# A change to a kernel

A Trainium2 kernel in raw Bass. Each change is traced through the code before it is run; then its result is given, and at the end why.

## The inputs

The reference program's inputs, by name, type and shape:

~~~text
x: float32 [8, 512, 1024]
ctx_512: float32 [8, 512, 256]
L0_ffn_select_weight: float32 [8, 1024, 8]
L0_ffn_select_mean_diff: float32 [8, 1024]
L0_ffn_imp_center: float32 [8]
L0_ffn_imp_slope: float32 [8]
L0_ffn_lora_update: float32 [8, 1024, 8]
L0_ffn_lora_degen: float32 [8, 1024, 8]
L0_ffn_bias_w: float32 [8, 1024]
L0_ffn_debias_w: float32 [8, 1024]
~~~

## The kernel

This version passes the check below. Parts that the changes do not touch are left out, as marked.

~~~python
import concourse.bass as bass
from concourse import mybir
from contextlib import ExitStack
def xattn_ffn(nc: bass.Bass, x, ctx_in, sel_w, sel_mu, imp_center, imp_slope, lora_up, lora_dn,
              bias_w, debias_w, out):
    f32, f16 = mybir.dt.float32, mybir.dt.float16
    ALU = mybir.AluOpType
    ACT = mybir.ActivationFunctionType
    AX = mybir.AxisListType
    P = 128
    B, S, E = x.shape
    CE = ctx_in.shape[2]
    D = 32
    KV = CE // D
    G = E // D // KV
    ST = S // P
    CB = CE // P
    NX, _, NS = sel_w.shape
    EC = E // P
    UNITS = B * KV
    TILES = B * ST
    EPS = 1e-5
    UP = 16.0
    EXP_SCALE = 1.0 / (UP * UP * D ** 0.5)
    SHIFT_UNIT = 4096.0
    NP3 = 3 * D
    STACK = NP3 + 1
    NE = NX * NS
    WC = 2 * NE + NX
    ONE_ROW = 96
    assert NE + NX <= ONE_ROW and G * D == P and S == 512 and NE + NX <= P
    q_scr = nc.dram_tensor("q_split", [B, 2, KV, P, S], f16, kind="Internal").ap()
    k_scr = nc.dram_tensor("k_split", [B, 2, CB, P, S], f16, kind="Internal").ap()
    o_scr = nc.dram_tensor("x_attended", [B, S, G, KV, D], f32, kind="Internal").ap()
    def wait(eng, sem, count):
        if not isinstance(count, int) or count > 0:
            eng.wait_ge(sem, count)
    with ExitStack() as keep:
        sem = lambda name: keep.enter_context(nc.semaphore(name))
        ident = keep.enter_context(nc.sbuf_tensor("ident", [P, P], f32))
        ones = keep.enter_context(nc.sbuf_tensor("ones", [P, P], f32))
        power = keep.enter_context(nc.sbuf_tensor("power", [P, 1], f32))
        consts_set, ident_set = sem("consts_set"), sem("ident_set")
        SLOTS = 4
        q_stack = keep.enter_context(nc.sbuf_tensor("q_stack", [STACK, SLOTS, G, S], f16))
        k_stack = keep.enter_context(nc.sbuf_tensor("k_stack", [STACK, SLOTS, S], f16))
        high_mem = keep.enter_context(nc.sbuf_tensor("high_mem", [P, SLOTS * S], f32))
        highs = high_mem[:].bitcast(f16).rearrange("p (k l s) -> p k l s", k=2, l=SLOTS)
        q_high, k_high = highs[:, 0], highs[:, 1]
        s_in = [sem(f"s_in{i}") for i in range(SLOTS)]
        m_in = [sem(f"m_in{i}") for i in range(SLOTS)]
        rows_set = sem("rows_set")
        def load_unit(sp, u):
# ... lines 54 to 61 stand in the diff
            for row, part in enumerate((0, 1, 0)):
                sp.dma_start(k_stack[row * D:(row + 1) * D, slot], k_scr[b, part, c, rows]).then_inc(s_in[slot], 16)
        GROUPS, EARLY = 4, 2
        xa_early = [keep.enter_context(nc.sbuf_tensor(f"xa{i}", [P, ST, E], f32)) for i in range(EARLY)]
        t_in = [sem(f"t_in{i}") for i in range(GROUPS * ST)]
        a_tiles = o_scr.rearrange("b (t p) g h d -> (b t) p (g h d)", p=P)
        kb = lambda name, shape: keep.enter_context(nc.sbuf_tensor(name, shape, f32))
        sel_sb = kb("sel_sb", [P, NX, EC, NS])
        upd_sb = kb("upd_sb", [P, NX, EC, NS])
        deg_sb = kb("deg_sb", [P, NX, EC, NS])
        deg_cols = kb("deg_cols", [P, EC, NE])
        mu_sb = kb("mu_sb", [P, NX, EC])
        deb_sb = kb("deb_sb", [P, NX, EC])
        w_all = kb("w_all", [P, EC, WC])
# ... lines 76 to 83 stand in the diff
        rank = kb("rank", [P, NX])
        w_in, b_in, zeroed, prep, folded = sem("w_in"), sem("b_in"), sem("zeroed"), sem("prep"), sem("folded")
        down_turned, down_copied, cst_done = sem("down_turned"), sem("down_copied"), sem("cst_done")
        with ExitStack() as own:
            sb = lambda name, shape, dt: own.enter_context(nc.sbuf_tensor(name, shape, dt))
            BANKS, SUMS = 3, 3
            row_max = sb("row_max", [P, 2, G * ST], f32)
            shift = sb("shift", [G * ST, 2, P], f16)
            v_in = sb("v_in", [P, 2, ST, D], f32)
            probs = sb("probs", [P, 2, ST, G, S], f32)
            sums = sb("sums", [P, SUMS, G, S], f32)
            den_t = sb("den_t", [P, S], f32)
            inv = sb("inv", [P, 2, S // D], f32)
            o_t = sb("o_t", [P, 2, S], f32)
            HALF = KV // 2
# ... lines 99 to 106 stand in the diff
            rstd = sb("rstd", [P, 2], f32)
            neg_mean = sb("neg_mean1", [P, 2], f32)
            psum = own.enter_context(nc.psum_tensor("psum", [P, 8, S], f32))
            s_ps, st_ps, o_ps = psum[:, 0:G], psum[:, G:G + BANKS], psum[:, G + BANKS]
            tail_mem = probs[:].rearrange("p s t g c -> p s (t g c)")
            as_tiles = lambda v: v.rearrange("p (t e) -> p t e", e=E)
            xa = xa_early + [as_tiles(tail_mem[:, s, 0:ST * E]) for s in range(2)]
            x_out = as_tiles(tail_mem[:, 1, ST * E:2 * ST * E])
            mixT = tail_mem[:, 0, ST * E:ST * E + ST * P].rearrange("p (t m) -> p t m", t=ST)
            y = as_tiles(prod_mem[:])
            yT = high_mem[:].rearrange("p (t c m) -> p t c m", t=2, m=P)
            stats3 = sb("stats3", [P, 2, 2, 6], f32)
# ... lines 119 to 124 left out
            rows = upd_sb[:].rearrange("p n c s -> p (n c s)")[:, 0:12 * ST * NX].rearrange(
                "p (j t n) -> p j t n", j=12, t=ST)
            y_sq = sb("y_sq", [P, 2, ST], f32)
            top = sb("top", [P, 2, ST], f32)
            z_e = sb("z_e", [P, ST, NX], f32)
            x_scale = sb("x_scale", [P, GROUPS, ST], f32)
            skip_part = sb("skip_part", [P, ST], f32)
            shift_in = [sem("shift_in0"), sem("shift_in1")]
            v_sem = [sem("v_in0"), sem("v_in1")]
            a_out = [sem("a_out0"), sem("a_out1")]
            xo_in, o_scaled = [sem("xo_in0"), sem("xo_in1")], sem("o_scaled")
            max_scored, reduced, max_turned = sem("max_scored"), sem("reduced"), sem("max_turned")
# ... lines 137 to 142 stand in the diff
            turned, high_done, low_done = sem("turned"), sem("high_done"), sem("low_done")
            split_out = sem("split_out")
            o_taken, den_taken, inv_made, o_made = sem("o_taken"), sem("den_taken"), sem("inv_made"), sem("o_made")
            t_out = [sem(f"t_out{i}") for i in range(ST)]
            ln_chain, gate_chain = sem("ln_chain"), sem("gate_chain")
            var_ready3, rstd_done3, y_done = sem("var_ready3"), sem("rstd_done3"), sem("y_done")
            y_turned, yT_done, z_done = sem("y_turned"), sem("yT_done"), sem("z_done")
            z_read, e_ready, e_done, mix_done = sem("z_read"), sem("e_ready"), sem("e_done"), sem("mix_done")
            mix_turned, mixT_done, r_done, final = sem("mix_turned"), sem("mixT_done"), sem("r_done"), sem("final")
            block = own.enter_context(nc.Block())
            NSC = ST * G
# ... lines 154 to 159 stand in the diff
            whole = lambda n: FIRST <= n < TILES
# ... lines 161 to 166 stand in the diff
                    scores = [("score", u, n) for n in range(BEGIN[u % 2][t], BEGIN[u % 2][t + 1])] if live(u) else []
                    half = MIDST[u % 2][t] - BEGIN[u % 2][t]
                    if u % 2 == 1 and t < PIECES and whole(tile_of(u)):
                        filled.append(("part", tile_of(u), t))
                    filled += scores[:half]
                    if t == 2 and live(u + 1):
                        filled.append(("max", u + 1, 0))
                    filled += scores[half:]
                    if t == (ST - 1 if u % 2 == 1 else 2) and live(u - 1):
# ... lines 176 to 191 left out
            pair = lambda first: psum[:, first:first + 2].rearrange("p a s -> p (a s)")
            r_ps = pair(G + BANKS - 1)
            LAST_R = 6
# ... lines 195 to 200 stand in the diff
            o_tiles = out.rearrange("b (t p) e -> (b t) p e", p=P)
            @block.gpsimd
            def _(pool):
# ... lines 204 to 210 left out
                def inverse_root(n):
                    k = n % 2
                    wait(pool, var_ready, n + 1)
                    wait(pool, xn_done, n - 1)
                    pool.tensor_tensor(rstd[:, k:k + 1], var_eps[:, k:k + 1], power[:], ALU.pow
                                       ).then_inc(rstd_done, 1)
# ... lines 217 to 223 stand in the diff
                pool.memset(mix[:], 0.0).then_inc(zeroed, 1)
                for n in range(NX):
                    pool.memset(rank[:, n:n + 1], float(NX - n)).then_inc(zeroed, 1)
# ... lines 227 to 234 stand in the diff
                    wait(pool, o_taken, u + 1)
                    turned_rows = o_t[:, u % 2].rearrange("p (a d) -> p a d", d=D)
                    pool.tensor_tensor(turned_rows, turned_rows,
                                       inv[:, u % 2].unsqueeze(2).to_broadcast([P, S // D, D]),
                                       ALU.mult).then_inc(o_scaled, 1)
                    wait(pool, xo_in[half], 16 * G * HALF * (u // KV + 1))
                    wait(pool, o_scaled, u + 1)
                    pool.tensor_tensor(o_all[:, half, :, h, :], o_all[:, half, :, h, :], turned_rows,
                                       ALU.add).then_inc(o_made, 1)
                def row_root(q, k, t):
# ... lines 245 to 252 left out
                    pool.tensor_scalar(neg_mr[:, k, t:t + 1], mv3[:, k, t, 0:1], rstd3[:, k, t:t + 1], -1.0,
                                       ALU.mult, ALU.mult).then_inc(rstd_done3, 1)
                for u in range(-AHEAD, UNITS + 2):
                    if u == UNITS + 1:
                        row_root(1, 1, 0)
                    if live(u - 1):
                        wait(pool, exped, NSC * u)
                        wait(pool, den_done, u - 1)
                        pool.tensor_tensor(sums[:, (2 * u - 1) % SUMS], probs[:, (u - 1) % 2, 2],
                                           probs[:, (u - 1) % 2, 3], ALU.add).then_inc(back_done, 1)
                    if live(u - 2):
                        normalise(u - 2)
                    if u % 2 == 1 and whole(tile_of(u) + 1):
                        inverse_root(tile_of(u) + 1)
# ... lines 267 to 269 left out
                    if live(u):
                        wait(pool, exped, NSC * u + NSC // 2)
                        wait(pool, den_done, u - 1)
                        pool.tensor_tensor(sums[:, 2 * u % SUMS], probs[:, u % 2, 0], probs[:, u % 2, 1],
                                           ALU.add).then_inc(front_done, 1)
                for n in range(ST + 1, TILES):
                    row_root(n // ST, n // ST % GROUPS, n % ST)
            @block.sync
# ... lines 278 to 294 stand in the diff
                                 shift[:, u % 2, :]).then_inc(shift_in[u % 2], 16)
                def load_v(u):
                    wait(sp, pv_done, ST * (u - 1))
                    sp.dma_start(v_in[:, u % 2], ctx_in[u // KV, :, u % KV * D:(u % KV + 1) * D]
                                 .rearrange("(t p) d -> p t d", p=P)).then_inc(v_sem[u % 2], 16)
                def store_half(u):
                    b, half = u // KV, u // HALF % 2
                    wait(sp, o_made, u + 1)
                    for g in range(G):
                        sp.dma_start(o_scr[b, :, g, half * HALF:(half + 1) * HALF, :]
                                     .rearrange("(a c) h d -> c a (h d)", c=D),
                                     o_all[g * D:(g + 1) * D, half].rearrange("c a h d -> c a (h d)")
                                     ).then_inc(a_out[half], 16)
                def load_addend(j, g):
                    b, half = j // 2, j % 2
                    wait(sp, a_out[half], 64 * b)
                    for h in range(HALF):
# ... lines 312 to 336 stand in the diff
                        store_split(n - 1)
# ... lines 338 to 346 stand in the diff
                        store_half(u - 3)
# ... lines 348 to 354 stand in the diff
                        for half in range(2):
                            sp.wait_ge(a_out[half], 64 * EARLY)
                        sp.wait_ge(low_done, PIECES * TILES)
                    if UNITS - KV <= u < UNITS:
                        n = u - (UNITS - KV)
                        sp.dma_start(xa_early[n // ST][:, n % ST, :], a_tiles[n]).then_inc(t_in[n], 16)
# ... lines 361 to 385 left out
                steps(sp, body)
                for t in range(ST):
                    sp.wait_ge(t_out[t], 16 * B)
# ... lines 389 to 396 stand in the diff
                        last = pe.matmul(s_ps[:, g, :], q_high[rows, u % SLOTS, t * P:(t + 1) * P],
                                         k_high[rows, u % SLOTS, :], start=True, stop=True)
                    last.then_inc(max_scored, 1)
                def bank_free(*use):
# ... lines 401 to 405 left out
                    if what == "den":
                        pe.wait_ge(den_taken, u + 1)
                    if what == "part":
# ... lines 409 to 421 stand in the diff
                    if begin == 0:
                        wait(pe, s_in[u % SLOTS], 96 * (u // SLOTS + 1))
                        wait(pe, shift_in[u % 2], 16 * (u // 2 + 1))
                    for n in range(begin, end):
                        t, g = n // G, n % G
                        bank_free("score", u, n)
                        for row in range(0, P, D):
                            last = pe.matmul(st_ps[row:row + D, bank_of["score", u, n], :],
                                             k_stack[:, u % SLOTS, t * P + row:t * P + row + D],
                                             q_stack[:, u % SLOTS, g, :], start=True, stop=True)
                        last.then_inc(scored, 1)
                def gather(u, t):
# ... lines 434 to 438 left out
                    wait(pe, exped, NSC * u + G * (t + 1))
                    for g in range(G):
                        last = pe.matmul(o_ps[g * D:(g + 1) * D, :], v_in[:, u % 2, t, :],
                                         probs[:, u % 2, t, g, :], start=(t == 0), stop=(t == ST - 1))
                    last.then_inc(pv_done, 1)
# ... lines 444 to 450 left out
                def last_denominators(u):
                    wait(pe, back_done, u + 1)
                    for g in range(G):
                        last = pe.matmul(st_ps[g * D:(g + 1) * D, bank_of["den", u, 0], :], ones[:, 0:D],
                                         sums[:, (2 * u + 1) % SUMS, g, :], start=False, stop=True)
                    last.then_inc(den_done, 1)
                def turn_max(u):
                    wait(pe, reduced, ST * (u + 1))
                    bank_free("max", u, 0)
                    pe.transpose(st_ps[0:G * ST, bank_of["max", u, 0], 0:P], row_max[:, u % 2, :], ident[:]).then_inc(max_turned, 1)
                def turn_down(half):
                    pe.wait_ge(prep, 1)
                    wait(pe, down_copied, half)
                    for i in range(4):
                        last = pe.transpose(o_ps[0:NE, i * P:(i + 1) * P], deg_cols[:, 4 * half + i, :], ident[:])
                    last.then_inc(down_turned, 1)
                def fold_constants():
                    pe.wait_ge(prep, 5)
                    pe.wait_ge(b_in, 48)
                    pe.wait_ge(down_copied, 2)
                    pe.matmul(o_ps[:, 0:WC + 2 * NX], ones[:], c_part[:], start=True, stop=True
                              ).then_inc(folded, 1)
                pe.wait_ge(consts_set, 3)
                for n in range(FIRST):
                    for i in range(PIECES):
                        turn_part(n, i)
                pe.wait_ge(rows_set, 1)
                for u in range(-AHEAD, UNITS + 2):
# ... lines 479 to 494 stand in the diff
                            if live(u - 1):
                                gather(u - 1, ST - 1)
                        elif live(u):
                            gather(u, t - 1)
                        if t == 2 and live(u + 1):
                            turn_max(u + 1)
                        if live(u):
                            score_keys(u, MIDST[u % 2][t], BEGIN[u % 2][t + 1])
                        if t == (ST - 1 if u % 2 == 1 else 2) and live(u - 1) and live(u):
                            first_denominators(u - 1)
                def turn(q, t):
# ... lines 506 to 510 left out
                    for c in range(EC):
                        last = pe.transpose(y_ps[:, t % 2, c, :], y[:, t % 2, c:E:EC], ident[:])
                    last.then_inc(y_turned, 1)
                def project(q, t):
# ... lines 515 to 521 left out
                    for c in range(EC):
                        last = pe.matmul(z_ps[:, t % 2, 0:WC], yT[:, t % 2, c, :], w_all[:, c, :],
                                         start=(c == 0), stop=(c == EC - 1))
                    last.then_inc(z_done, 1)
                def turn_mix(q):
# ... lines 527 to 531 left out
                    for t in range(ST):
                        last = pe.transpose(mix_ps[:, t, :], mix[:, t, :], ident[:])
                    last.then_inc(mix_turned, 1)
                def result(q, t):
                    n = ST * q + t
                    wait(pe, mixT_done, q + 1)
                    if n - 1 in SPREAD and n - 3 not in SPREAD:
                        wait(pe, yT_done, ST * B + n - (ST * B - LAST_R) - 2)
                    else:
                        wait(pe, final, previous(n) + 1)
                    for half in range(2):
                        last = pe.matmul(result_bank(n)[:, half * 512:(half + 1) * 512], mixT[:, t, :],
                                         down[:, half * 512:(half + 1) * 512], start=True, stop=True)
                    last.then_inc(r_done, 1)
# ... lines 546 to 581 left out
            def _(act):
                def copy_down(half):
                    act.wait_ge(down_turned, half + 1)
                    act.activation(down[0:NE, :].rearrange("m (p c) -> m c p", c=EC)[:, 4 * half:4 * half + 4, :],
                                   o_ps[0:NE].rearrange("m (c p) -> m c p", p=P), ACT.Copy
                                   ).then_inc(down_copied, 1)
                def copy_constants():
                    act.wait_ge(folded, 1)
                    act.activation(cst[:], o_ps[:, 0:WC + 2 * NX], ACT.Copy).then_inc(cst_done, 1)
                    act.wait_ge(cst_done, 1)
                    act.activation(neg_slope[:], cst[:, WC + NX:], ACT.Copy, scale=-1.0).then_inc(cst_done, 1)
                def make_shift(u):
                    wait(act, max_turned, u + 1)
                    wait(act, shift_in[u % 2], 16 * (u // 2))
                    act.activation(shift[:, u % 2, :], st_ps[0:G * ST, bank_of["max", u, 0], 0:P], ACT.Copy,
                                   scale=-1.0 / SHIFT_UNIT).then_inc(shift_made, 1)
# ... lines 598 to 604 stand in the diff
                    wait(act, rstd_done, n + 1)
                    act.activation(xn[:, n % 2], xn[:, n % 2], ACT.Copy, scale=rstd[:, n % 2:n % 2 + 1]
                                   ).then_inc(xn_done, 1)
# ... lines 608 to 634 stand in the diff
                                   xa[k][:, t, :].rearrange("p (g h d) -> p h g d", h=KV, g=G),
                                   ACT.Identity, scale=rstd3[:, k, t:t + 1], bias=neg_mr[:, k, t:t + 1]).then_inc(y_done, 1)
                for u in range(-AHEAD, UNITS):
                    tile = tile_of(u)
                    def centring_pass():
                        if u % 2 == 0 and whole(tile):
                            scale_centred(tile)
                        if u % 2 == 1 and whole(tile + 1):
                            centre(tile + 1)
# ... lines 644 to 652 stand in the diff
                        if live(u):
                            s = u % 2
                            for n in range(BEGIN[u % 2][t], BEGIN[u % 2][t + 1]):
                                keys, g = n // G, n % G
# ... lines 657 to 659 left out
                                if n == MIDST[u % 2][2] and live(u + 1):
# ... lines 661 to 664 left out
                                act.activation(probs[:, s, keys, g, :], st_ps[:, bank_of["score", u, n], :], ACT.Exp,
                                               scale=EXP_SCALE).then_inc(exped, 1)
# ... lines 667 to 708 left out
                        normalise(q + 1, after, 3)
                        copy_yT(q + 1, 2)
# ... lines 711 to 736 stand in the diff
                    wait(dve, max_scored, ST * u + t + 1)
                    dve.reduce_max(row_max[:, u % 2, t:G * ST:ST], s_ps[:], AX.X).then_inc(reduced, 1)
# ... lines 739 to 746 left out
                def invert(u):
                    wait(dve, den_taken, u + 1)
                    wait(dve, o_made, u - 1)
                    dve.reciprocal(inv[:, u % 2, :], den_t[:, 0:S:D]).then_inc(inv_made, 1)
                def moments(n):
# ... lines 752 to 761 stand in the diff
                    dve.bn_aggr(mv[:, n % 2], stats[:, n % 2]).then_inc(mv_done, 1)
                def guard(n):
                    k = n % 2
                    dve.wait_ge(mv_done, n + 1)
                    dve.tensor_scalar(neg_mean[:, k:k + 1], mv[:, k, 0:1], -1.0, None, ALU.mult)
                    dve.tensor_scalar_add(var_eps[:, k:k + 1], mv[:, k, 1:2], EPS).then_inc(var_ready, 1)
                def low_part(n, i):
                    cols = slice(n % 2 * P, (n % 2 + 1) * P)
# ... lines 770 to 784 stand in the diff
                    variance(n)
                    guard(n)
                statistics(0)
                for n in range(FIRST):
# ... lines 789 to 795 stand in the diff
                    n, s = ST * q + t, t % 2
                    wait(dve, t_in[ST * k + t], 16 * (q // GROUPS + 1))
                    dve.bn_stats(stats3[:, s, 0, :], xa[k][:, t, 0:512])
                    dve.bn_stats(stats3[:, s, 1, :], xa[k][:, t, 512:1024]).then_inc(ln_chain, 1)
                    dve.wait_ge(ln_chain, LN * n + 1)
# ... lines 801 to 808 stand in the diff
                            low_part(n, t)
                        if t == 0 and live(u - 2) and u % 2 == 0:
                            take_denominators(u - 2)
                        if t == 0 and live(u - 1):
# ... lines 813 to 826 stand in the diff
                        if u * ST + t in range(ST * UNITS - 6, ST * UNITS - 2):
                            row_moments(0, 0, u * ST + t - (ST * UNITS - 6))
                def read_z(q, pair):
                    n = ST * q + 2 * pair
                    wait(dve, mix_done, q)
                    wait(dve, z_done, n + 2)
                    dve.tensor_tensor(z_sb[:, 2 * pair:2 * pair + 2, :], z_ps[:, :, 0:WC],
                                      cst[:, 0:WC].unsqueeze(1).to_broadcast([P, 2, WC]), ALU.subtract
                                      ).then_inc(z_read, 1)
                row = lambda j: rows[:, j]
                over = lambda v: v.unsqueeze(1).to_broadcast([P, ST, NX])
# ... lines 838 to 862 left out
                def gates(q, k):
# ... lines 864 to 878 left out
                    dve.tensor_tensor(mix[:, :, 0:NE].rearrange("p t (n s) -> p t n s", n=NX),
                                      z_sb[:, :, NE:2 * NE].rearrange("p t (n s) -> p t n s", n=NX),
                                      mix[:, :, NE:NE + NX].unsqueeze(3).to_broadcast([P, ST, NX, NS]),
                                      ALU.mult).then_inc(mix_done, 1)
                    assert count[0] == GATE, count
                def finish(q, k, t):
# ... lines 885 to 891 left out
                    for g in range(G):
                        last = dve.scalar_tensor_tensor(out=by_head(x_out[:, t, :], g),
# ... lines 894 to 897 left out
                    last.then_inc(final, 1)
                def body(q, k, more, before):
                    following = more and not (isinstance(q, int) and q == B - 1)
                    after, last = (k + 1) % GROUPS, (k - 1) % GROUPS
# ... lines 902 to 949 left out
~~~

## The check

Each version is built for the chip and then run in the instruction-level simulator with its race detector on. The run must end, and the outputs must be finite and agree with the reference within bounds. A version can fail by a data race, a semaphore race, a deadlock, NaN or inf, wrong values, a read of memory that it has not written, or a refusal by the build. The simulator fills memory that was never written with NaN and refuses most reads of bytes that still belong to an earlier tile.

## Change 1, to the kernel above

~~~diff
--- before.py
+++ after.py
@@ -54,8 +54,9 @@
             b, h, slot = u // KV, u % KV, u % SLOTS
             c, rows = h * D // P, slice(h * D % P, h * D % P + D)
             high = k_scr[b, 0, c, rows]
-            sp.dma_start(q_high[:, slot], q_scr[b, 0, h]).then_inc(m_in[slot], 16)
-            sp.dma_start(k_high[:, slot], high.unsqueeze(0).to_broadcast([G, D, S])).then_inc(m_in[slot], 16)
+            if u > 0:
+                sp.dma_start(q_high[:, slot], q_scr[b, 0, h]).then_inc(m_in[slot], 16)
+                sp.dma_start(k_high[:, slot], high.unsqueeze(0).to_broadcast([G, D, S])).then_inc(m_in[slot], 16)
             by_group = lambda part: q_scr[b, part, h].rearrange("(g d) s -> d g s", d=D)
             for row, part in enumerate((0, 0, 1)):
                 sp.dma_start(q_stack[row * D:(row + 1) * D, slot], by_group(part)).then_inc(s_in[slot], 16)
@@ -76,8 +77,6 @@
         down = kb("down", [P, E])
         mix = kb("mix", [P, ST, P])
         prod_mem = kb("prod_mem", [P, 2 * KV * P])
-        prod = xa_early[0][:].rearrange("p t e -> p (t e)")[:, 0:3 * NX * NS * EC].rearrange(
-            "p (k n s c) -> p k n s c", k=3, n=NX, s=NS)
         c_part = kb("c_part", [P, WC + 2 * NX])
         cst = kb("cst", [P, WC + 2 * NX])
         neg_slope = kb("neg_slope", [P, NX])
@@ -99,8 +98,20 @@
             o_all = sb("o_all", [P, 2, S // D, HALF, D], f32)
             xin, xn = xa_early[EARLY - 1][:, 0:2], xa_early[EARLY - 1][:, 2:4]
             cin = sb("cin", [P, 2, CE], f32)
-            q_parts = prod_mem[:].bitcast(f16).rearrange("p (l h s) -> p l h s", l=2, h=KV)
-            k_parts = sb("k_parts", [P, 2, CB, 2 * P], f16)
+            first_use = probs[:, 1].rearrange("p t g s -> p (t g s)")
+            Q_PART, K_PART, PRODUCTS = KV * 2 * P, CB * 2 * P, 3 * NX * NS * EC
+            cin_early = first_use[:, Q_PART + K_PART:Q_PART + K_PART + ST * CE].rearrange("p (n e) -> p n e", e=CE)
+            prod = first_use[:, Q_PART + K_PART + ST * CE:Q_PART + K_PART + ST * CE + PRODUCTS].rearrange(
+                "p (k n s c) -> p k n s c", k=3, n=NX, s=NS)
+            q_main = prod_mem[:].bitcast(f16).rearrange("p (l h s) -> p l h s", l=2, h=KV)
+            k_main = sb("k_parts", [P, 2, CB, 2 * P], f16)
+            q_early = first_use[:, 0:Q_PART].bitcast(f16).rearrange("p (l h s) -> p l h s", l=2, h=KV)
+            k_early = first_use[:, Q_PART:Q_PART + K_PART].bitcast(f16).rearrange("p (l c s) -> p l c s", l=2, c=CB)
+            UPFRONT = 2 + ST
+            x_tile = lambda n: xa_early[0][:, n - 2] if 2 <= n < UPFRONT else xin[:, n % 2]
+            c_tile = lambda n: cin_early[:, n - 2] if 2 <= n < UPFRONT else cin[:, n % 2]
+            q_parts_of = lambda n: q_early if n // 2 == 1 else q_main
+            k_parts_of = lambda n: k_early if n // 2 == 1 else k_main
             stats = sb("stats", [P, 2, 2, 6], f32)
             mv = sb("mv", [P, 2, 2], f32)
             var_eps = sb("var_eps", [P, 2], f32)
@@ -137,6 +148,8 @@
             shift_made, scored, exped, pv_done = sem("shift_made"), sem("scored"), sem("exped"), sem("pv_done")
             front_done, back_done, den_done = sem("front_done"), sem("back_done"), sem("den_done")
             x_in = [sem("x_in0"), sem("x_in1")]
+            x_first = [sem(f"x_first{i}") for i in range(UPFRONT)]
+            first_in, early_out = sem("first_in"), sem("early_out")
             stats_done, mv_done, var_ready = sem("stats_done"), sem("mv_done"), sem("var_ready")
             rstd_done, xn_done = sem("rstd_done"), sem("xn_done")
             centred = sem("centred")
@@ -154,6 +167,7 @@
             AHEAD = 2
             LEAD = ST + ST // 2
             live = lambda u: 0 <= u < UNITS
+            stored = lambda pairs: 32 * (pairs - 1) if pairs > 1 else 32 * pairs
             maxima_at = lambda u, t: ((u * ST + t + LEAD) // ST, (t + LEAD) % ST)
             FIRST, PIECES = ST + 1, 3
             tile_of = lambda u: (u + AHEAD) // 2 + FIRST
@@ -161,6 +175,7 @@
             BEGIN = ((0, 4, 9, 13, NSC), (0, 4, 8, 12, NSC))
             MIDST = ((2, 6, 11, 15), (2, 6, 10, 14))
             CENTRE_AT = (13, NSC)
+            DOWN_AT, FOLD_AT = ((-AHEAD, ST - 1), (1 - AHEAD, 0)), (1 - AHEAD, ST - 1)
             filled = [("part", n, i) for n in range(FIRST) for i in range(PIECES)]
             for u in range(-AHEAD, UNITS + 2):
                 for t in range(ST):
@@ -195,6 +210,11 @@
             SPREAD = {ST * B - LAST_R + i: (r_ps, pair(0), pair(2))[i % 3] for i in range(LAST_R)}
             result_bank = lambda n: SPREAD.get(n, r_ps)
             previous = lambda n: n - 3 if n - 3 in SPREAD else n - 1
+            def x_landed(eng, n):
+                if n < UPFRONT:
+                    eng.wait_ge(x_first[n], 32)
+                else:
+                    eng.wait_ge(x_in[n % 2], 32 * ((n - UPFRONT) // 2 + 1))
             def steps(eng, body):
                 for q in range(B + 1):
                     body(q, q % GROUPS, q < B, q > 0)
@@ -217,7 +237,7 @@
                 pool.wait_ge(consts_set, 3)
                 pool.memset(k_stack[NP3:STACK], SHIFT_UNIT).then_inc(rows_set, 1)
                 pool.wait_ge(rows_set, 1)
-                for n in range(2):
+                for n in range(3):
                     inverse_root(n)
                 pool.memset(c_part[:], 0.0).then_inc(zeroed, 1)
                 pool.memset(down[:], 0.0).then_inc(zeroed, 1)
@@ -227,8 +247,31 @@
                 pool.wait_ge(zeroed, 3 + NX)
                 pool.memset(down[ONE_ROW:ONE_ROW + 1, :], 1.0).then_inc(zeroed, 1)
                 pool.wait_ge(zeroed, 4 + NX)
-                for n in range(2, FIRST + 1):
+                for n in range(3, FIRST):
                     inverse_root(n)
+                pool.wait_ge(w_in, 80)
+                for n, w in enumerate((sel_sb, upd_sb)):
+                    pool.tensor_copy(w_all[:, :, n * NE:(n + 1) * NE].rearrange("p c (n s) -> p c n s", n=NX),
+                                     w[:].rearrange("p n c s -> p c n s"))
+                pool.tensor_copy(deg_cols[:].rearrange("p c (n s) -> p c n s", n=NX),
+                                 deg_sb[:].rearrange("p n c s -> p c n s"))
+                pool.tensor_scalar(w_all[:, :, 2 * NE:], mu_sb[:].rearrange("p n c -> p c n"), -2.0, None,
+                                   ALU.mult).then_inc(prep, 1)
+                inverse_root(FIRST)
+                for n, (w, m) in enumerate(((sel_sb, mu_sb), (upd_sb, deb_sb))):
+                    pool.tensor_tensor(prod[:, n], w[:].rearrange("p n c s -> p n s c"),
+                                       m[:].unsqueeze(2).to_broadcast([P, NX, NS, EC]), ALU.mult)
+                pool.tensor_scalar(prod[:, 2, :, 1, :], mu_sb[:], -1.0, None, ALU.mult).then_inc(prep, 1)
+                pool.wait_ge(prep, 2)
+                pool.tensor_tensor(prod[:, 2, :, 0, :], prod[:, 2, :, 1, :], mu_sb[:], ALU.mult).then_inc(prep, 1)
+                pool.wait_ge(prep, 3)
+                both, mean = prod[:, 0:2].rearrange("p k n s c -> p (k n s) c"), prod[:, 2, :, 0, :]
+                for i, width in enumerate((4, 2, 1)):
+                    for terms, total in ((both, c_part[:, 0:2 * NE]), (mean, c_part[:, 2 * NE:WC])):
+                        sum_to = total.unsqueeze(2) if width == 1 else terms[:, :, 0:width]
+                        last = pool.tensor_tensor(sum_to, terms[:, :, 0:width], terms[:, :, width:2 * width], ALU.add)
+                    last.then_inc(prep, 1)
+                    pool.wait_ge(prep, 4 + i)
                 def normalise(u):
                     half, h = u // HALF % 2, u % HALF
                     wait(pool, inv_made, u + 1)
@@ -278,17 +321,29 @@
             def _(sp):
                 def load_x(n):
                     b, t = n // ST, n % ST
-                    wait(sp, centred, n - 1)
-                    wait(sp, turned, PIECES * (n - 2) + 1)
-                    sp.dma_start(xin[:, n % 2, :], x[b, t * P:(t + 1) * P, :]).then_inc(x_in[n % 2], 16)
-                    sp.dma_start(cin[:, n % 2, :], ctx_in[b, t * P:(t + 1) * P, :]).then_inc(x_in[n % 2], 16)
+                    last_use = n - UPFRONT if n < UPFRONT + 2 else n - 2
+                    landed = x_first[n] if n < UPFRONT else x_in[n % 2]
+                    if n >= UPFRONT:
+                        sp.wait_ge(centred, last_use + 1)
+                        sp.wait_ge(turned, PIECES * last_use + 1)
+                    sp.dma_start(x_tile(n), x[b, t * P:(t + 1) * P, :]).then_inc(landed, 16)
+                    sp.dma_start(c_tile(n), ctx_in[b, t * P:(t + 1) * P, :]).then_inc(landed, 16)
+                def load_first_highs(pair):
+                    last = 2 * pair + 1
+                    cols = slice(2 * pair * P, 2 * (pair + 1) * P)
+                    sp.wait_ge(high_done, PIECES * last + 2)
+                    sp.dma_start(q_high[:, 0, cols], q_parts_of(last)[:, 0, 0, :]).then_inc(first_in, 16)
+                    for g in range(G):
+                        sp.dma_start(k_high[g * D:(g + 1) * D, 0, cols], k_parts_of(last)[0:D, 0, 0, :]
+                                     ).then_inc(first_in, 16)
                 def store_split(n):
                     b, cols = n // ST, slice((n - 1) % ST * P, (n % ST + 1) * P)
+                    landed = early_out if n // 2 == 1 else split_out
                     wait(sp, low_done, PIECES * (n + 1))
                     sp.dma_start(q_scr[b, :, :, :, cols].rearrange("l h p s -> p (l h) s"),
-                                 q_parts[:].rearrange("p l h s -> p (l h) s")).then_inc(split_out, 16)
+                                 q_parts_of(n)[:].rearrange("p l h s -> p (l h) s")).then_inc(landed, 16)
                     sp.dma_start(k_scr[b, :, :, :, cols].rearrange("l h p s -> p (l h) s"),
-                                 k_parts[:].rearrange("p l h s -> p (l h) s")).then_inc(split_out, 16)
+                                 k_parts_of(n)[:].rearrange("p l h s -> p (l h) s")).then_inc(landed, 16)
                 def send_shift(u):
                     wait(sp, shift_made, u + 1)
                     sp.dma_start(q_stack[NP3:STACK, u % SLOTS].rearrange("r g s -> r (g s)"),
@@ -312,25 +367,32 @@
                         cols = slice(((half * HALF + h) * G + g) * D, ((half * HALF + h) * G + g + 1) * D)
                         sp.dma_start(o_all[g * D:(g + 1) * D, half, :, h, :],
                                      x[b, :, cols].rearrange("(a c) d -> c a d", c=D)).then_inc(xo_in[half], 16)
-                for n in range(2):
+                for n in range(FIRST):
                     load_x(n)
                 for dst, src in ((sel_sb, sel_w), (upd_sb, lora_up), (deg_sb, lora_dn)):
                     sp.dma_start(dst[:].rearrange("p n c s -> p n (c s)"),
                                  src.rearrange("n (p c) s -> p n (c s)", c=EC)).then_inc(w_in, 16)
                 sp.dma_start(mu_sb[:], sel_mu.rearrange("n (p c) -> p n c", c=EC)).then_inc(w_in, 16)
                 sp.dma_start(deb_sb[:], debias_w.rearrange("n (p c) -> p n c", c=EC)).then_inc(w_in, 16)
-                for n in range(ST):
-                    load_x(n + 2)
-                    if n % 2 == 1:
-                        store_split(n)
-                load_x(ST + 2)
-                sp.wait_ge(split_out, 64)
-                for u in range(SLOTS):
-                    load_unit(sp, u)
+                load_first_highs(0)
+                store_split(1)
+                load_x(FIRST)
                 sp.wait_ge(zeroed, 3)
                 sp.dma_start(down[NE:NE + NX, :], bias_w).then_inc(b_in, 16)
                 sp.dma_start(c_part[0:1, WC:WC + NX], imp_center.rearrange("(o n) -> o n", o=1)).then_inc(b_in, 16)
                 sp.dma_start(c_part[0:1, WC + NX:], imp_slope.rearrange("(o n) -> o n", o=1)).then_inc(b_in, 16)
+                load_first_highs(1)
+                store_split(3)
+                load_x(FIRST + 1)
+                sp.wait_ge(split_out, 32)
+                sp.wait_ge(early_out, 32)
+                load_unit(sp, 0)
+                load_unit(sp, 1)
+                load_v(0)
+                load_unit(sp, 2)
+                send_shift(0)
+                load_x(FIRST + 2)
+                load_unit(sp, 3)
                 for u in range(-AHEAD, UNITS + 2):
                     n = tile_of(u)
                     if u % 2 == 0 and (n - 1) % 2 == 1 and FIRST <= n - 1 < TILES:
@@ -338,9 +400,9 @@
                     if SLOTS <= u + 3 < UNITS:
                         wait(sp, scored, NSC * u)
                         if (u + 3) % KV == 0:
-                            sp.wait_ge(split_out, 64 * ((u + 3) // KV + 1))
+                            sp.wait_ge(split_out, stored(2 * ((u + 3) // KV + 1)))
                         load_unit(sp, u + 3)
-                    if live(u + 1):
+                    if live(u) and live(u + 1):
                         load_v(u + 1)
                         send_shift(u + 1)
                     if live(u - 3) and (u - 3) % HALF == HALF - 1:
@@ -348,7 +410,7 @@
                     if live(u + 1):
                         for g in ((1,), (2, 3), (), (0,))[u % HALF]:
                             load_addend((u + 1) // HALF, g)
-                    if u % 2 == 0 and n + 2 < TILES:
+                    if live(u) and u % 2 == 0 and n + 2 < TILES:
                         load_x(n + 2)
                     if u == UNITS - KV:
                         sp.wait_ge(prep, 5)
@@ -389,8 +451,10 @@
             @block.tensor
             def _(pe):
                 def score_rows(u, t):
-                    if t == 0:
-                        wait(pe, m_in[u % SLOTS], 16 * 2 * (u // SLOTS + 1))
+                    if u == 0 and t == 0:
+                        pe.wait_ge(first_in, 16 * 2 * (G + 1))
+                    elif t == 0:
+                        pe.wait_ge(m_in[u % SLOTS], 16 * 2 * (u // SLOTS + (u % SLOTS > 0)))
                     wait(pe, reduced, ST * u + t)
                     for g in range(G):
                         rows = slice(g * D, (g + 1) * D)
@@ -409,13 +473,13 @@
                         pe.wait_ge(low_done, PIECES * u + n + 1)
                 def turn_part(n, i):
                     if i == 0:
-                        wait(pe, x_in[n % 2], 32 * (n // 2 + 1))
+                        x_landed(pe, n)
                     else:
                         wait(pe, xn_done, n + 1)
                     bank_free("part", n, i)
                     bank = st_ps[:, bank_of["part", n, i], :]
                     for c in range(CB if i == 0 else KV // 2):
-                        src = cin[:, n % 2] if i == 0 else xn[:, n % 2, (i - 1) * E // 2:i * E // 2]
+                        src = c_tile(n) if i == 0 else xn[:, n % 2, (i - 1) * E // 2:i * E // 2]
                         last = pe.transpose(bank[:, c * P:(c + 1) * P], src[:, c * P:(c + 1) * P], ident[:])
                     last.then_inc(turned, 1)
                 def score_keys(u, begin, end):
@@ -479,16 +543,16 @@
                     for t in range(ST):
                         if live(maxima_at(u, t)[0]):
                             score_rows(*maxima_at(u, t))
-                        if u == -AHEAD and t >= ST // 2:
-                            turn_down(t - ST // 2)
-                        if u == 1 - AHEAD and t == 0:
-                            fold_constants()
                         if t == ST - 1 and live(u - 1) and live(u) and u % 2 == 0:
                             last_denominators(u - 1)
                         if t == 0 and live(u - 2) and u % 2 == 0:
                             last_denominators(u - 2)
                         if u % 2 == 1 and t < PIECES and whole(tile_of(u)):
                             turn_part(tile_of(u), t)
+                        if (u, t) in DOWN_AT:
+                            turn_down(DOWN_AT.index((u, t)))
+                        if (u, t) == FOLD_AT:
+                            fold_constants()
                         if live(u):
                             score_keys(u, BEGIN[u % 2][t], MIDST[u % 2][t])
                         if t == 0:
@@ -598,7 +662,7 @@
                 def centre(n):
                     wait(act, var_ready, n + 1)
                     wait(act, turned, PIECES * (n - 1))
-                    act.activation(xn[:, n % 2], xin[:, n % 2, :], ACT.Identity, scale=1.0,
+                    act.activation(xn[:, n % 2], x_tile(n), ACT.Identity, scale=1.0,
                                    bias=neg_mean[:, n % 2:n % 2 + 1]).then_inc(centred, 1)
                 def scale_centred(n):
                     act.wait_ge(centred, n + 1)
@@ -608,27 +672,33 @@
                 def high_part(n, i):
                     cols = slice(n % 2 * P, (n % 2 + 1) * P)
                     wait(act, turned, PIECES * n + i + 1)
-                    if n % 2 == 0 and i == 0:
-                        wait(act, split_out, 32 * (n // 2))
+                    if n % 2 == 0 and i == 0 and n >= ST:
+                        act.wait_ge(split_out, stored(n // 2))
                     bank = st_ps[:, bank_of["part", n, i], :]
                     if i == 0:
-                        act.activation(k_parts[:, 0, :, cols],
+                        act.activation(k_parts_of(n)[:, 0, :, cols],
                                        bank[:, 0:CE].rearrange("p (c s) -> p c s", s=P), ACT.Copy, scale=UP
                                        ).then_inc(high_done, 1)
                     else:
-                        act.activation(q_parts[:, 0, 4 * i - 4:4 * i, cols],
+                        act.activation(q_parts_of(n)[:, 0, 4 * i - 4:4 * i, cols],
                                        bank.rearrange("p (c s) -> p c s", s=P), ACT.Copy, scale=UP
                                        ).then_inc(high_done, 1)
-                for n in range(FIRST):
-                    centre(n)
+                high_part(0, 0)
+                centre(0)
+                scale_centred(0)
+                high_part(0, 1)
+                centre(1)
+                high_part(0, 2)
+                for n in range(1, FIRST):
+                    high_part(n, 0)
                     scale_centred(n)
-                    for i in range(PIECES):
+                    centre(n + 1)
+                    for i in range(1, PIECES):
                         high_part(n, i)
-                centre(FIRST)
                 def normalise(q, k, t):
                     n = ST * q + t
                     if n == 0:
-                        act.wait_ge(split_out, 64 * B)
+                        act.wait_ge(split_out, stored(2 * B))
                     wait(act, rstd_done3, 2 * n + 2)
                     wait(act, y_turned, n - 1)
                     act.activation(y[:, t % 2, :].rearrange("p (h g d) -> p h g d", h=KV, g=G),
@@ -644,9 +714,9 @@
                     for t in range(ST):
                         if u % 2 == 1 and t < PIECES and whole(tile):
                             high_part(tile, t)
-                        if u == -AHEAD and t >= ST // 2:
-                            copy_down(t - ST // 2)
-                        if u == 1 - AHEAD and t == 0:
+                        if (u, t) in DOWN_AT:
+                            copy_down(DOWN_AT.index((u, t)))
+                        if (u, t) == FOLD_AT:
                             copy_constants()
                         if t == ST - 1 and not live(u):
                             centring_pass()
@@ -711,26 +781,6 @@
                 steps(act, body)
             @block.vector
             def _(dve):
-                def ffn_weights():
-                    dve.wait_ge(w_in, 80)
-                    dve.wait_ge(zeroed, 4 + NX)
-                    for n, w in enumerate((sel_sb, upd_sb)):
-                        dve.tensor_copy(w_all[:, :, n * NE:(n + 1) * NE].rearrange("p c (n s) -> p c n s", n=NX),
-                                        w[:].rearrange("p n c s -> p c n s"))
-                    dve.tensor_copy(deg_cols[:].rearrange("p c (n s) -> p c n s", n=NX),
-                                    deg_sb[:].rearrange("p n c s -> p c n s"))
-                    dve.tensor_scalar(w_all[:, :, 2 * NE:], mu_sb[:].rearrange("p n c -> p c n"), -2.0, None,
-                                      ALU.mult).then_inc(prep, 1)
-                    for n, (w, m) in enumerate(((sel_sb, mu_sb), (upd_sb, deb_sb))):
-                        dve.tensor_tensor(prod[:, n], w[:].rearrange("p n c s -> p n s c"),
-                                          m[:].unsqueeze(2).to_broadcast([P, NX, NS, EC]), ALU.mult)
-                    dve.scalar_tensor_tensor(out=prod[:, 2, :, 0, :], in0=mu_sb[:], scalar=-1.0, in1=mu_sb[:],
-                                             op0=ALU.mult, op1=ALU.mult).then_inc(prep, 1)
-                    dve.wait_ge(prep, 2)
-                    for n in range(2):
-                        dve.reduce_sum(c_part[:, n * NE:(n + 1) * NE],
-                                       prod[:, n].rearrange("p n s c -> p (n s) c"), AX.X).then_inc(prep, 1)
-                    dve.reduce_sum(c_part[:, 2 * NE:WC], prod[:, 2, :, 0, :], AX.X).then_inc(prep, 1)
                 def largest(u, t):
                     if t == 0:
                         wait(dve, max_turned, u - 1)
@@ -752,10 +802,10 @@
                     first_moments(n)
                     last_moments(n)
                 def first_moments(n):
-                    dve.wait_ge(x_in[n % 2], 32 * (n // 2 + 1))
-                    dve.bn_stats(stats[:, n % 2, 0, :], xin[:, n % 2, 0:512])
+                    x_landed(dve, n)
+                    dve.bn_stats(stats[:, n % 2, 0, :], x_tile(n)[:, 0:512])
                 def last_moments(n):
-                    dve.bn_stats(stats[:, n % 2, 1, :], xin[:, n % 2, 512:1024]).then_inc(stats_done, 1)
+                    dve.bn_stats(stats[:, n % 2, 1, :], x_tile(n)[:, 512:1024]).then_inc(stats_done, 1)
                 def variance(n):
                     dve.wait_ge(stats_done, n + 1)
                     wait(dve, xn_done, n - 1)
@@ -770,15 +820,15 @@
                     dve.wait_ge(high_done, PIECES * n + i + 1)
                     bank = st_ps[:, bank_of["part", n, i], :]
                     if i == 0:
-                        dve.scalar_tensor_tensor(out=k_parts[:, 1, :, cols],
+                        dve.scalar_tensor_tensor(out=k_parts_of(n)[:, 1, :, cols],
                                                  in0=bank[:, 0:CE].rearrange("p (c s) -> p c s", s=P), scalar=UP,
-                                                 in1=k_parts[:, 0, :, cols], op0=ALU.mult, op1=ALU.subtract
+                                                 in1=k_parts_of(n)[:, 0, :, cols], op0=ALU.mult, op1=ALU.subtract
                                                  ).then_inc(low_done, 1)
                     else:
                         heads = slice(4 * i - 4, 4 * i)
-                        dve.scalar_tensor_tensor(out=q_parts[:, 1, heads, cols],
+                        dve.scalar_tensor_tensor(out=q_parts_of(n)[:, 1, heads, cols],
                                                  in0=bank.rearrange("p (c s) -> p c s", s=P), scalar=UP,
-                                                 in1=q_parts[:, 0, heads, cols], op0=ALU.mult, op1=ALU.subtract
+                                                 in1=q_parts_of(n)[:, 0, heads, cols], op0=ALU.mult, op1=ALU.subtract
                                                  ).then_inc(low_done, 1)
                 def statistics(n):
                     moments(n)
@@ -789,7 +839,6 @@
                     statistics(n + 1)
                     for i in range(PIECES):
                         low_part(n, i)
-                ffn_weights()
                 LN = 2
                 ARGS, GATE = 7, 15
                 def row_moments(q, k, t):
@@ -801,8 +850,10 @@
                     dve.bn_aggr(mv3[:, k, t, :], stats3[:, s]).then_inc(ln_chain, 1)
                 for u in range(-AHEAD, UNITS + 1):
                     n = tile_of(u)
-                    early, late = u % 2 == 0 and whole(n + 1), u % 2 == 1 and whole(n)
+                    early, late = live(u) and u % 2 == 0 and whole(n + 1), u % 2 == 1 and whole(n)
                     for t in range(ST):
+                        if u == 1 - AHEAD and t == 2:
+                            statistics(FIRST + 1)
                         if live(maxima_at(u, t)[0]):
                             largest(*maxima_at(u, t))
                         if late and t < PIECES:
@@ -813,14 +864,14 @@
                             take_rows(u - 1)
                         if t == 1 and live(u - 2):
                             invert(u - 2)
-                        if early and t == 0 and u == -AHEAD:
+                        if early and t == 0 and u == 0:
                             first_moments(n + 1)
                         if early and t == 1:
                             last_moments(n + 1)
                         if early and t == 2:
                             variance(n + 1)
                             guard(n + 1)
-                        if u % 2 == 1 and t == ST - 1 and whole(tile_of(u + 1) + 1):
+                        if live(u) and u % 2 == 1 and t == ST - 1 and whole(tile_of(u + 1) + 1):
                             first_moments(tile_of(u + 1) + 1)
                         if t == ST - 1 and live(u - 1) and live(u) and u % 2 == 0:
                             take_denominators(u - 1)
~~~

### Trace

1. The diff, in order.
 - `load_unit`: skips the q_high/k_high loads for u = 0.
 - `prod` moves from xa_early[0] into `first_use` = probs[:, 1]. cin_early, q_early and k_early are placed there too, with the selectors `x_tile`, `c_tile`, `q_parts_of`, `k_parts_of`.
 - New semaphores: x_first[6], first_in, early_out.
 - New `stored`, DOWN_AT, FOLD_AT, `x_landed`.
 - Pool: the FFN weight preparation arrives from DVE, with new `prep` increments.
 - SP: load_x, load_first_highs, store_split and the prologue order.
 - PE: score_rows waits, turn_part sources, places of turn_down and fold.
 - ACT: centre source, high_part waits, prologue order, copy places.
 - DVE: ffn_weights removed, x_landed, statistics(6) at u = -1, t = 2.

2. Sizes. G = 4 from `G * D == P`, so E = 128·KV and CE = 32·KV. `heads = slice(4 * i - 4, 4 * i)` for i = 1, 2 gives KV = 8, E = 1024, CE = 256, EC = 8, CB = 2, ST = 4, FIRST = 5, UPFRONT = 6. In `first_use` (ST·G·S = 8192 words), Q_PART = 2048, K_PART = 512 and cin_early = 1024, so `prod` starts at 3584. The regions are disjoint. New SBUF is views only, so no space sum is needed.

3. x loads. Tiles 0..4, then 5, raise x_first[n] to 32 each. Tiles 0 and 1 use xin/cin, and 2..5 use xa_early[0][:, 0..3] with cin_early 0..3. Tile 6 reuses xin slot 0 with last_use = 0: centred ≥ 1, turned ≥ 1. Tile 7 has last_use 1. Tile 8 has last_use 6. `x_landed(6)` waits x_in[0] ≥ 32 and tile 8 waits 64, which matches one load pair each. This closes.

4. Does m_in count right after unit 0 is skipped? Slot 0 receives nothing for u = 0, so unit 4 waits 32·(1+0) = 32; slot 1 waits 32·(0+1) = 32 for unit 1. Unit 0 waits first_in ≥ 160: two pairs of 1 + 4 DMAs at 16. Closed.

5. Could the prologue hang? SP's load_first_highs(0) needs high_done ≥ 5 and store_split(1) needs low_done ≥ 6; both need only tiles 0 and 1, already loaded. load_x(5) follows. ACT's `centre(n + 1)` for n = 4 needs var_ready 6, which DVE's statistics(5) gives from x_first[5]. Pool's inverse_root(5) precedes the product sums and needs only that. send_shift(0) needs unit 0's maxima; load_x(6), load_unit(0) and load_unit(1) are issued before it, and DVE's statistics(6) needs only tile 6. No printed cycle appears.

6. Legality of the Pool work: every operand (w_all, deg_cols, prod, c_part, mu_sb, sel_sb, upd_sb, deg_sb, deb_sb) is SBUF, and only tensor_copy, tensor_scalar and tensor_tensor are used. The Trainium skill's GPSIMD page says consecutive Pool instructions do not form a barrier between Q7 cores. All operands here use the same partitions, and the dependent steps carry `prep` waits.

7. Count `prep` by hand.
 - tensor_scalar into w_all: 1.
 - `pool.tensor_scalar(prod[:, 2, :, 1, :], ...)`: 2.
 - The product into prod[:, 2, :, 0, :]: 3.
 - Loop i = 0, width 4: `last.then_inc(prep, 1)` gives 4.
 - i = 1, width 2: 5.
 - i = 2, width 1: 6.
 
 Only at i = 2 is `sum_to = total.unsqueeze(2)`, so c_part[:, 0:WC] is written only by the two instructions leading to 6. The removed DVE block counted 1, 2, then two sums 3 and 4, then a last sum 5, so a wait for 5 covered every write to c_part.

8. Who reads c_part? `fold_constants` begins `pe.wait_ge(prep, 5)` and feeds `c_part[:]` to the matmul as rhs. No hunk edits that wait. At prep = 5 the width-2 sums have finished, and the width-1 sums that write c_part are still to come. Is the matmul ordered behind them by anything else?

9. Other waits in front of the fold at (u, t) = (-1, 3).
 - b_in ≥ 48 depends on SP's `zeroed` ≥ 3, which is before the sums.
 - down_copied ≥ 2 depends on down_turned and prep ≥ 1.
 - turn_part(5, 1..2) needs xn_done ≥ 6, hence rstd_done ≥ 6, given by inverse_root(5), which Pool issues before the sums.
 - score_rows(1, ·) needs `reduced` from DVE. DVE's statistics(6) needs xn_done ≥ 5 and x_in[0].
 - The next Pool signal after the sums is inverse_root(6), used by ACT's scale_centred(6) at u = 0, after the fold.
 
 The body of bank_free is partly left out. The printed lines show no edge from prep = 6 to PE, so the width-1 writes and the matmul's read of c_part are unordered.

10. Remaining place: reuse of k_main and q_main. load_first_highs(0) reads `k_main[0:D, 0, 0, :]` and `q_main[:, 0, 0, :]` by DMA, signalling first_in. ACT's high_part(4, 0) overwrites k_main columns 0:128 after `act.wait_ge(split_out, stored(2))` = 32, which signals only store_split(1). The first_in wait is on PE in score_rows(0, 0), and ACT has none in its prologue. The Trainium skill's DMA page says completion is not FIFO per issuing engine, so the earlier DMAs are not shown finished by split_out. This is a second possible race, though a simulator that orders one queue's DMAs might not report it.

11. Reuse of probs[:, 1]. The first Exp into slot 1 comes at u = 1, after scale_centred(6) on ACT waited rstd_done ≥ 7, which Pool raises after the sums. early_out ≥ 32 precedes load_unit(0), hence s_in and `scored`. Both uses close.

12. `stored`: pair index 1 goes to early_out, so split_out counts 32 per other pair; stored(1) = 32, stored(2) = 32, stored(4) = 96. SP waits both split_out 32 and early_out 32 before load_unit(0). Consistent.

13. Weighing: the build, the loads and the prologue trace through without a cycle. The fold accepts prep = 5 while the final writes to c_part come under 6, which leaves the PE read and the Pool writes unordered on every schedule. Wrong constants could follow, but the race detector should report the data race first. The k_main reuse points the same way. The forecast is a data race.

Verdict before the run: it fails with a data race (chance of passing: 4 in 100).

### Result

The version failed with a data race.

~~~text
RaceCondition: Single-core race (core 0)
READ(c_part) without proper synchronization with prior op WRITE(c_part) which is Pool instruction #41, but this READ is only synchronized with Pool instructions through #40.
Prior Instruction I-109 :  PL TensorTensor wait:S[prep]>=5 out=[dt.float32@c_part_set:[[152, 128], [1, 128]]] in=[dt.float32@probs_set+11776:[[16384, 128], [8, 128]], dt.float32@probs_set+11777:[[16384, 128], [8, 128]]] op=AluOpType.add 
Current Instruction I-2877 :  PE Matmult wait:S[down_copied]>=2 out=[dt.float32@psum_set+3584:[[4096, 128], [1, 152]]] in=[dt.float32@c_part_set:[[152, 128], [1, 152]], dt.float32@ones_set:[[128, 128], [1, 128]]] start_tensor_calc=True stop_tensor_calc=True tile_size=(128, 128) tile_position=(0, 0)  update:S[folded]++1
~~~

## Trying a fix

Steps 7 to 9 found it: I-109, Pool #41, writes `c_part` under `prep` 6, while I-2877 is covered only through #40. `fold_constants` needs 6; the SP wait carries the same stale 5. Step 10's possible reuse race gets a `first_in` wait for all ten DMAs, 160.

~~~diff
--- before.py
+++ after.py
@@ -414,5 +414,5 @@
                         load_x(n + 2)
                     if u == UNITS - KV:
-                        sp.wait_ge(prep, 5)
+                        sp.wait_ge(prep, 6)
                         for half in range(2):
                             sp.wait_ge(a_out[half], 64 * EARLY)
@@ -530,5 +530,5 @@
                     last.then_inc(down_turned, 1)
                 def fold_constants():
-                    pe.wait_ge(prep, 5)
+                    pe.wait_ge(prep, 6)
                     pe.wait_ge(b_in, 48)
                     pe.wait_ge(down_copied, 2)
@@ -675,4 +675,5 @@
                     if n % 2 == 0 and i == 0 and n >= ST:
                         act.wait_ge(split_out, stored(n // 2))
+                        act.wait_ge(first_in, 16 * 2 * (G + 1))
                     bank = st_ps[:, bank_of["part", n, i], :]
                     if i == 0:
~~~

`prep` ends at 6, so both width-1 sums precede the matmul, and Pool reaches 6 without the fold. The `first_in` wait cannot block: `load_first_highs(1)` needs `high_done` 11, raised before `high_part(4, 0)`, and 160 counts every increment. By itself, without the `split_out` wait in front, a wait for 80 could mix the pairs. No space is added. The remaining risk is another race hidden behind the first, likely at bank or buffer reuse in the reordered prologue, where some lines are left out. Chance of passing: 82 in 100.

The patched version passed the check.

The pass confirms the fold's wait at 6; the patched version was not run on a chip. That wait cures the fault. The `first_in` wait adds more order than needed: by the rule of step 10's page the `split_out` wait already covers those reads. With it, `high_part(4, 0)` also waits for pair 1's loads. No run tested the SP wait alone, so it is not proven needed. The printed loads behind the SP wait write `xa_early`, which `prod` has left, so the printed lines show no need for 6 there.

## Why change 1 failed

The rule comes from the code: a reader must be ordered after the last write that it needs, and where only a semaphore does that, the wait must be for at least the count that covers that write. The removed DVE block raised 5 with its last sum, so the fold's wait for 5 protected every sum in `c_part` before the change.

A chip is exposed too: the Trainium skill's architecture page says engines synchronize only through semaphores, so the matmul may read the memset zeros and give wrong constants. Not run.

The trace in hindsight. Steps 7 to 9 decided it. Step 9 rested on `bank_free`, partly left out; the message settles that doubt.

Step 7 is false in "is written only by the two instructions leading to 6": `pool.memset(c_part[:], 0.0)` writes those columns earlier. It is also false in "a wait for 5 covered every write to c_part": two SP DMAs write the columns of `c_part` from `WC` on, and the fold's wait for `b_in` at 48 covers those.

Step 10 is false in "This is a second possible race". The overwrite needs the earlier DMAs only to have finished reading, and within one queue of one engine a later packet's write comes after an earlier packet's read. By the rule of the page that the step cites, 128- and 32-partition DMAs both take k = 16, so `split_out` at 32 covers all 16 engines. This rests on that rule: the patched version adds a `first_in` wait there, so its pass does not test it. Step 13's "The k_main reuse points the same way" falls with it.

Step 5 is false in "both need only tiles 0 and 1". ACT runs `centre(2)` before `high_part(1, 1)`, and DVE runs `statistics(2)` before `low_part(1, 0)`, so both also need tile 2, which is loaded by then. It is false too in "needs only that" and "needs only tile 6": `inverse_root(5)` also waits for `xn_done` at 4, and `statistics(6)` waits for `xn_done` at 5, as step 9 says. Its finding of no cycle stands, since the patched version keeps this order and ran to the end.

To carry over. When a change adds, drops or moves increments of a semaphore, recount it up to the increment that covers the last write to the shared buffer, and compare every wait on it, unedited ones too, with that count.
